# A change to a kernel

A Trainium2 kernel in raw Bass. Each change is traced through the code before it is run; then its result is given, and at the end why.

## The inputs

The reference program's inputs, by name, type and shape:

~~~text
x: float32 [3125, 128]
src: int32 [53125]
dst: int32 [53125]
edge_weight: float32 [53125]
L0_gnn_Wl: float32 [4, 128, 128]
L0_gnn_bl: float32 [4, 128]
L0_gnn_Wr: float32 [4, 128, 128]
L0_gnn_ln_w: float32 [4, 128]
L0_gnn_ln_b: float32 [4, 128]
L1_gnn_W: float32 [128, 128]
L1_gnn_b: float32 [128]
L2_gnn_Wq: float32 [128, 128]
L2_gnn_Wk: float32 [128, 128]
L2_gnn_Wv: float32 [128, 128]
L2_gnn_Wo: float32 [128, 128]
L2_gnn_bo: float32 [128]
L2_gnn_bn1_g: float32 [128]
L2_gnn_bn1_b: float32 [128]
L2_gnn_bn2_g: float32 [128]
L2_gnn_bn2_b: float32 [128]
L2_gnn_W1: float32 [128, 256]
L2_gnn_b1: float32 [256]
L2_gnn_W2: float32 [256, 128]
L2_gnn_b2: float32 [128]
L3_gnn_W: float32 [128, 128]
L3_gnn_b: float32 [128]
~~~

## The kernel

This version passes the check below. Parts that the changes do not touch are left out, as marked.

~~~python
import numpy as np
import concourse.bass as bass
from concourse import mybir
from contextlib import ExitStack, contextmanager
fp32, fp16, bf16, i32 = mybir.dt.float32, mybir.dt.float16, mybir.dt.bfloat16, mybir.dt.int32
ALU = mybir.AluOpType
ACT = mybir.ActivationFunctionType
AX = mybir.AxisListType
N, E, C = 3125, 53125, 128
HEADS, HD = 8, 16
TILE = 125
NT = N // TILE
LANES = 128
CH = -(-E // LANES)
# ... lines 15 to 17 left out
WN = 5
NW = N // WN
# ... lines 20 to 34 left out
BLK = 500
NBLK = N // BLK
EPS = 1e-5
GRP = 4
NG = CH // GRP
VW = C + HEADS
# ... lines 41 to 49 left out
assert max(len(ts) for ts in GTILES) <= 2
FIRST_CHUNK = [min(c for c in range(CH) if t in CTILES[c]) for t in range(NT)]
LAST_CHUNK = [max(c for c in range(CH) if t in CTILES[c]) for t in range(NT)]
FIRST_OF = [c // GRP for c in FIRST_CHUNK]
LAST_OF = [c // GRP for c in LAST_CHUNK]
SPILL = 15
SPRAY = (slice(0, 112), slice(112, TILE))
NORM_BOUND = 56.0
Q_TOP, V_TOP = 14, 7
K_SCALE, Q_SCALE, V_SCALE = 0, 1, 2
ALPHA_LN = 4096.0
LN_BOUND = 11.4
class Steps:
    def __init__(self, eng, sem):
        self.eng, self.sem, self.n, self.base = eng, sem, 0, 0
    def done(self, ins):
        ins.then_inc(self.sem, 1)
        self.n += 1
    def wait(self):
        self.eng.wait_ge(self.sem, self.base + self.n)
    def run(self, ins):
        self.done(ins)
        self.wait()
    @contextmanager
    def loop(self, count, per):
        n0, base0 = self.n, self.base
        with self.eng.Fori(0, count) as i:
            self.base = base0 + i * per
            yield i
            assert self.n - n0 == per, (self.n - n0, per)
        self.base = base0
        self.n = n0 + per * count
def load_registers(nc, engine, row, hi, in_range=None):
    _, vals = nc.values_load_multi_w_load_instructions(row, engines=[engine], min_val=0, max_val=hi,
                                                       skip_runtime_bounds_check_because=in_range)
    return vals
def build(nc, x, src, dst, Wl, bl, Wr, ln_w, ln_b, W1g, b1g, Wq, Wk, Wv, Wo, bo, bn1_g, bn1_b,
          bn2_g, bn2_b, W1, b1, W2, b2, W3g, b3g, out):
    ET = mybir.EngineType
    V, S, G, T = nc.vector, nc.scalar, nc.gpsimd, nc.tensor
    dram = lambda name, shape, dt: nc.dram_tensor(name, shape, dt, kind="Internal").ap()
# ... lines 91 to 98 left out
    counts_d = dram("counts_d", (TILE, (NT - SPILL) * N), fp16)
    ctx = ExitStack()
    with ctx:
        def sb(name, shape, dt, scope=ctx):
            return scope.enter_context(nc.sbuf_tensor(name, shape, dt))
        def sem(name):
            return ctx.enter_context(nc.semaphore(name))
        ps = [ctx.enter_context(nc.psum_tensor(f"bank{i}", [128, 512], fp32)) for i in range(8)]
        ident = sb("ident", [128, 128], fp32)
        alpha = sb("alpha", [128, 8], fp32)
        inv_alpha = sb("inv_alpha", [128, 8], fp32)
        ident_a = sb("ident_a", [128, 5, TILE], bf16)
# ... lines 111 to 113 left out
        att_scale = sb("att_scale", [128, 4], fp32)
# ... lines 115 to 140 left out
        with s1:
# ... lines 142 to 223 left out
            with nc.Block() as block:
# ... lines 225 to 268 left out
                def _(pool):
# ... lines 270 to 298 left out
                def _(dve):
# ... lines 300 to 397 left out
                def _(pe):
# ... lines 399 to 423 left out
        counts_all = sb("counts_all", [128, NT * N + 3], fp16)
        counts = counts_all[0:TILE, 0:NT * N].rearrange("p (s d) -> p s d", s=NT)
        s2 = ExitStack()
        with s2:
# ... lines 428 to 430 left out
            past = t("past", [LANES, WN + 1, NW], fp16)
# ... lines 432 to 472 left out
            with nc.Block() as block:
                @block.sync
                def _(sp):
# ... lines 476 to 479 left out
                def _(pool):
# ... lines 481 to 485 left out
                def _(dve):
# ... lines 487 to 533 left out
                def _(pe):
# ... lines 535 to 590 left out
                def _(act):
# ... lines 592 to 647 left out
        def pipeline(eng, l, early, late, start=None, between=None):
            q = BLK // TILE
            first, second = l % 2, (l + 1) % 2
# ... lines 651 to 678 left out
        counts_back = sem("counts_back")
# ... lines 680 to 684 left out
        bn_area = shared[:, BLK:2 * BLK]
        wkvq = bn_area[:, 0:3 * C].rearrange("p (w c) -> p w c", w=3)
        bcol = bn_area[:, 3 * C:3 * C + 8]
        bst = bn_area[:, 3 * C + 8:3 * C + 8 + (NBLK + 1) * 6].rearrange("p (b s) -> p b s", s=6)
        bmv = bn_area[:, 3 * C + 50:3 * C + 52]
# ... lines 690 to 697 left out
        def layers(ls):
            sl = ExitStack()
            with sl:
# ... lines 701 to 721 left out
                bias = t("bias" + tag, [3, C], fp32)
# ... lines 723 to 733 left out
                with nc.Block() as block:
                    @block.tensor
                    def _(pe):
                        def sums(l, b, nt, p, sources=range(NT)):
                            pin, w = parts[PIN[l]], nt * TILE
                            if sources[0] == 0:
                                wait_before_last(pe, "agg_scaled", l, b)
                            for s in sources:
                                if l > ls[0] and s % q == 0:
                                    pe.wait_ge(w_S("parts_ready"), at("parts_ready", l - 1, s // q, 1))
                                for part in range(2):
                                    last = T.matmul(agg_ps[p][:, 0:w], pin[:, s, part, :], counts[:, s, bass.ds(b * BLK, w)],
                                                    start=(s + part == 0), stop=(s + part == NT))
                            if sources[-1] < NT - 1:
                                return
                            last.then_inc(w_S("agg_done"), 1)
                            if W_SELF[l] is not None:
                                wait_before_last(pe, "xt_copied", l, b)
                                for j in range(nt):
                                    for part in range(2):
                                        last = T.matmul(xt_ps[p][:, j * TILE:(j + 1) * TILE], pin[:, b * q + j, part, :],
                                                        ident_a[0:TILE, min(l, 4), :], start=(part == 0), stop=(part == 1))
                                last.then_inc(w_S("xt_done"), 1)
                        def project(l, b, nt, p):
                            own = W_SELF[l] is not None
                            wait_before_last(pe, "y_free", l, b)
                            pe.wait_ge(layer_in, loaded(l))
                            if own:
                                pe.wait_ge(bias_step, BIAS_STEPS * (ls.index(l) + 1))
                                T.matmul(y_ps[p][0:TILE, 0:nt * C], ones3[:, :],
                                         bias_rows[:, 0:nt, :].rearrange("p j c -> p (j c)"), start=True, stop=False, skip_group_check=True)
                                pe.wait_ge(w_S("xt_copied"), at("xt_copied", l, b, 1))
                            pe.wait_ge(w_S("agg_scaled"), at("agg_scaled", l, b, 1))
                            for j in range(nt):
                                y = y_ps[p][0:TILE, j * C:(j + 1) * C]
                                cols = slice(j * TILE, (j + 1) * TILE)
                                if own:
                                    T.matmul(y, xt_sb[:, cols], wt[:, 1, :], start=False, stop=False, skip_group_check=True)
                                last = T.matmul(y, agg_sb[:, cols], wt[:, 0, :], start=not own, stop=True, skip_group_check=own)
                            last.then_inc(w_S("y_done"), 1)
# ... lines 774 to 797 left out
                        ahead = 4 * q
# ... lines 799 to 803 left out
                    def _(act):
# ... lines 805 to 835 left out
                    def _(dve):
                        st = Steps(dve, w_S("ln_step"))
                        def scale(l, b, nt, p):
# ... lines 839 to 851 left out
                        def finish(l, b, nt, p):
# ... lines 853 to 857 left out
                            def statistics(of, k):
                                for j in range(nt):
                                    last = V.bn_stats(stats[:, j, :], of(j))
                                st.run(last)
                                dve.sem_inc(stats_taken, 1)
                                for j in range(nt):
                                    last = V.bn_aggr(mv[:, j, :], stats[:, j, :])
                                last.then_inc(w_S("stats_ready"), 1)
                                dve.wait_ge(w_S("std_ready"), at("std_ready", l, b, k))
                                st.run(V.reciprocal(rstd[:, 0:nt], std[:, 0:nt]))
# ... lines 868 to 965 left out
                    def _(sp):
                        if ls[0] == 0:
                            sp.dma_start(deg_d.unsqueeze(0), inv_deg[0:1, 0:N]).then_inc(deg_stored, 16)
                        for l in ls:
# ... lines 970 to 977 left out
                            if l < 4:
                                sp.dma_start(lnw[:, :], ln_w[l, :].unsqueeze(0).to_broadcast([TILE, C])).then_inc(layer_in, 16)
                                sp.dma_start(lnb[:, :], ln_b[l, :].unsqueeze(0).to_broadcast([TILE, C])).then_inc(layer_in, 16)
                            if KINDS[l] == "message":
                                for i, w in enumerate((Wk, Wv, Wq)):
                                    sp.dma_start(wkvq[:, i, :], w).then_inc(bn_in, 16)
                                for i, col in enumerate((bn1_g, bn1_b)):
                                    sp.dma_start(bcol[:, i:i + 1], col.unsqueeze(1)).then_inc(bn_in, 16)
                            if l == 0:
# ... lines 987 to 989 left out
                                for rows in SPRAY:
                                    sp.dma_start(counts_d[rows, :], counts_all[rows, SPILL * N:NT * N]).then_inc(counts_saved, 16)
# ... lines 992 to 998 left out
        arena_at = [SPILL * N + 16 - (SPILL * N) % 16]
        def carve(shape, dt=fp32):
            lanes, dims = shape[0], shape[1:]
            n = int(np.prod(dims)) * (1 if dt == fp16 else 2)
# ... lines 1003 to 1014 stand in the diff
        def transposed(pe, out_ps, tiles, nt):
# ... lines 1016 to 1020 left out
        def blocks():
            for b in range(NBLK + 1):
                yield b, b * BLK, min(BLK, N - b * BLK), b * (BLK // TILE), min(BLK, N - b * BLK) // TILE
        def column(ap):
            return ap.unsqueeze(1)
# ... lines 1026 to 1031 stand in the diff
            RING = 3
            DEEP = 3
# ... lines 1034 to 1061 left out
            q_out_done = sem("q_out_done")
# ... lines 1063 to 1075 left out
            away_ready = sem("away_ready")
# ... lines 1077 to 1079 left out
            tile_taken = sem("tile_taken")
# ... lines 1081 to 1087 left out
            gen_added = sem("gen_added")
            arena_at[0] = arena_mid
            s4 = ExitStack()
            with s4:
# ... lines 1092 to 1103 left out
                every = list(blocks())
# ... lines 1105 to 1107 left out
                with nc.Block() as block:
                    @block.sync
                    def _(sp):
# ... lines 1111 to 1121 left out
                    def _(pool):
# ... lines 1123 to 1132 left out
                    def _(pe):
                        pe.wait_ge(w_scaled, 3)
                        for i, (b, d0, w, t0, nt) in enumerate(order):
# ... lines 1136 to 1138 left out
                            for j in range(nt):
                                n = first_tile[i] + j
                                hn = hn_T[i % 2][:, j * TILE:(j + 1) * TILE]
# ... lines 1142 to 1148 left out
                    def _(dve):
# ... lines 1150 to 1178 left out
                    def _(act):
                        act.wait_ge(bn_var, 1)
                        S.activation(bcol[:, 2:3], bmv[:, 1:2], ACT.Sqrt, bias=eps_t[:, 0:1]).then_inc(bn_std, 1)
                        act.wait_ge(bn_ready, 1)
                        def norm(i):
# ... lines 1184 to 1187 left out
                            S.activation(hn_T[i % 2][:, 0:w], ps[2 + i % 2][:, 0:w], ACT.Identity,
                                         scale=bcol[:, 4:5], bias=bcol[:, 5:6]).then_inc(hn_ready, 1)
                        norm(0)
                        for i, (b, d0, w, t0, nt) in enumerate(order):
# ... lines 1192 to 1195 left out
                            for j in range(nt):
                                n = first_tile[i] + j
                                act.wait_ge(qkv_done, n + 1)
                                S.copy(kv_out[i % 2][:, j, :], kv_ps[n % 3][0:TILE, 0:2 * C]).then_inc(kv_copied, 1)
            tile_ps = [ps[4 + i][:, 0:2 * VW].rearrange("p (h c) -> p h c", h=2) for i in range(2)]
            pick_ps = [ps[2], ps[3], ps[1]]
            rel16 = away[:, :, :, :].rearrange("p w k n -> p (w k n)")[:, 0:CH]
# ... lines 1203 to 1208 stand in the diff
                    sp.dma_start(q_d.rearrange("(t p) c -> p t c", p=TILE), Q[:, :, :, :].rearrange("p t h c -> p t (h c)")
                                 ).then_inc(q_out_done, 16)
# ... lines 1211 to 1216 stand in the diff
                def _(pool):
                    wide = windows_spanned(ET.Pool)
# ... lines 1219 to 1228 left out
                    with pool.Else():
                        pool.wait_ge(oh_ready, 1)
                        pool.sem_inc(pool_waits, 1)
                        pool.wait_ge(q_out_done, 16)
                        pool.sem_inc(pool_waits, 1)
                        with pool.Fori(0, CH) as c:
                            pool.wait_ge(gen_added, c * NT + 1)
# ... lines 1236 to 1243 left out
                def _(dve):
# ... lines 1245 to 1249 left out
                    dve.sem_inc(gen_added, 1)
# ... lines 1251 to 1256 left out
                    def low_part(n):
                        dve.wait_ge(hi_part, n + 1)
                        if n >= DEEP:
# ... lines 1260 to 1265 stand in the diff
                                dve.wait_ge(seg_done, n + 1)
                                high, low = (tile_ps[tile % 2][0:TILE, part, :] for part in range(2))
# ... lines 1268 to 1273 stand in the diff
                            one_hots(n)
                        for g in range(NG):
# ... lines 1276 to 1284 left out
                            V.tensor_reduce(out=sums_ps[g % 2], in_=prod[:, :, :].rearrange("p k (h c) -> p (k h) c", h=HEADS),
                                            axis=AX.X, op=ALU.add).then_inc(score_sum, 1)
# ... lines 1287 to 1295 left out
                            V.tensor_tensor(VA[g % 2][:, :, 0:C].rearrange("p k (h c) -> p k h c", h=HEADS),
                                            kv[:, r, :, C:2 * C].rearrange("p k (h c) -> p k h c", h=HEADS),
                                            a_ps[g % 2].unsqueeze(3).to_broadcast([LANES, GRP, HEADS, HD]),
# ... lines 1299 to 1308 stand in the diff
                            q_parts = kv[:, 0, 1, 0:C].bitcast(fp16)
                            V.tensor_tensor(prod[:, 1, :], q_parts[:, 0:C], q_parts[:, C:2 * C], ALU.add).then_inc(gen_q, 1)
# ... lines 1311 to 1314 left out
                            V.tensor_reduce(out=score[0][:, 0:HEADS], in_=prod[:, 0, :].rearrange("p (h c) -> p h c", h=HEADS),
                                            axis=AX.X, op=ALU.add).then_inc(score_sum, 1)
                            dve.wait_ge(score_sum, c + 1)
                            V.tensor_scalar(score[0][:, 0:HEADS], score[0][:, 0:HEADS], 5.0, -5.0, ALU.min, ALU.max).then_inc(gen_score, 1)
# ... lines 1319 to 1322 left out
                            with dve.Fori(0, NT) as w:
                                dve.wait_ge(gen_added, c * NT + w + 1)
                                V.tensor_scalar(oh32, iota_n[:, 0:TILE], rel_all[:, bass.ds(w, 1)], None,
                                                ALU.is_equal).then_inc(gen_oh, 1)
# ... lines 1327 to 1332 stand in the diff
                    wide = windows_spanned(ET.PE)
                    def spread(n):
                        if n:
                            pe.wait_ge(away_ready, n)
                        T.matmul(ps[0][:, :], ident_h[0:NG, n:n + 1].to_broadcast([NG, LANES]), rel_rows[:, :],
                                 start=True, stop=True).then_inc(spread_done, 1)
                    def pick(n):
                        pe.wait_ge(ohT_ready, n + 1)
                        if n >= DEEP:
                            pe.wait_ge(prod_ready, n - DEEP + 1)
# ... lines 1343 to 1350 left out
                    def sums(n):
                        pe.wait_ge(oh_ready, n + 1)
                        pe.wait_ge(hi_part, n + 1)
                        pe.wait_ge(lo_part, n + 1)
                        for w, tile in enumerate(GTILES[n]):
                            if tile >= 2 and n == FIRST_OF[tile]:
                                pe.wait_ge(tile_taken, 2 * (tile - 1))
                            for k in range(GRP):
                                c = n * GRP + k
                                if tile in CTILES[c]:
# ... lines 1361 to 1366 stand in the diff
                            last = T.transpose(ps[1][:, :].bitcast(fp16)[0:NG, k * LANES:(k + 1) * LANES],
                                               rel16.rearrange("p (g k) -> p g k", k=GRP)[:, :, k], ident_h[:, :])
                        last.then_inc(rel_step, 1)
                        pe.wait_ge(rel_step, REL_COPIED)
                        spread(0)
                        for n in range(DEEP):
# ... lines 1373 to 1392 stand in the diff
                    def distances(n):
# ... lines 1394 to 1397 left out
                        for w in range(nw):
                            last = S.activation(away[0:TILE, w, :, :].rearrange("p k n -> p (k n)"), ps[0][0:TILE, :], ACT.Abs,
                                                bias=lane_bias[0:TILE, w:w + 1])
                        last.then_inc(away_ready, 1)
                    def turned_one_hots(n):
                        act.wait_ge(away_ready, n + 1)
                        if n >= DEEP:
                            act.wait_ge(qe_done, n - DEEP + 1)
                        nw = len(GTILES[n])
                        flat = lambda tile: tile.rearrange("p w k n -> p (w k n)")
                        S.activation(flat(ohT[n % DEEP][:, 0:nw, :, :]), flat(away[0:TILE, 0:nw, :, :]), ACT.Relu,
                                     bias=lane_bias[0:TILE, 2:3], scale=-1.0).then_inc(ohT_ready, 1)
                    def high_part(n):
                        act.wait_ge(va_ready, n + 1)
# ... lines 1412 to 1417 stand in the diff
                        for n in range(DEEP):
                            distances(n)
                            turned_one_hots(n)
                        for g in range(NG):
# ... lines 1422 to 1427 left out
                                act.wait_ge(lo_part, g - 1)
# ... lines 1429 to 1452 stand in the diff
            res = shared[0:TILE, BLK:BLK + 4 * C].rearrange("p (t c) -> p t c", c=C)
            w3 = w1[:, 0:C]
            bias = carve([3, C])
            bias_rest = carve([3, C])
            bias_part = carve([3, 3, C // 2]).bitcast(bf16)
            bias_row = carve([3, C // 2]).bitcast(bf16)
            bias_rows = t("bias_rows6", [3, BLK // TILE, C], bf16)
            ones3 = inv_deg[0:3, N:N + (TILE + 1) // 2].bitcast(bf16)[:, 0:TILE]
# ... lines 1461 to 1482 stand in the diff
            bn2_ready = sem("bn2_ready")
# ... lines 1484 to 1486 left out
            ff_done = sem("ff_done")
# ... lines 1488 to 1492 left out
            u_step = sem("u_step")
# ... lines 1494 to 1506 stand in the diff
                        sp.wait_ge(SEMS["z_ready"], at("z_ready", 5, b, 1))
                        sp.dma_start(out[d0:d0 + w, :].rearrange("(t p) c -> p t c", p=TILE),
                                     xn[:, t0:t0 + nt, :]).then_inc(SEMS["out_done"], 16)
# ... lines 1510 to 1522 stand in the diff
                            pe.wait_ge(hid_copied, b)
                        for j in range(2):
                            last = T.matmul(ps[4 + j][:, 0:w], w1[:, j * C:(j + 1) * C], hn[:, 0:w], start=True, stop=True)
                        last.then_inc(hid_done, 1)
                    def held_product(s, n):
                        for part in range(2):
                            last = T.matmul(ps[n][:, 0:BLK], x2[:, s, part, :], counts[:, s, n * BLK:(n + 1) * BLK],
                                            start=(s + part == 0), stop=(s + part == NT))
                        return last
                    def held_sums(t0, nt):
                        pe.wait_ge(x2_new, t0 // (BLK // TILE) + 1)
# ... lines 1534 to 1555 stand in the diff
                        if b < NBLK:
                            hidden(b + 1, every[b + 1][2])
# ... lines 1558 to 1560 left out
                        for j in range(nt):
                            y = ps[6 + b % 2][0:TILE, j * C:(j + 1) * C]
# ... lines 1563 to 1576 stand in the diff
                                for part in range(2):
                                    last = T.matmul(ps[n - HELD][:, 0:w], x2[:, s, part, :], counts[:, s, d0:d0 + w],
# ... lines 1579 to 1586 left out
                    def project(n, nt):
                        wait_before_last(pe, "y_free", 5, n)
                        T.matmul(ps[6 + n % 2][0:TILE, 0:nt * C], ones3,
                                 bias_rows[:, 0:nt, :].rearrange("p j c -> p (j c)"), start=True, stop=False, skip_group_check=True)
                        pe.wait_ge(SEMS["xt_copied"], at("xt_copied", 5, n, 1))
                        pe.wait_ge(SEMS["agg_scaled"], at("agg_scaled", 5, n, 1))
                        for j in range(nt):
                            y = ps[6 + n % 2][0:TILE, j * C:(j + 1) * C]
                            cols = slice(j * TILE, (j + 1) * TILE)
                            T.matmul(y, hid[n % 2][:, 1, cols], w3, start=False, stop=False, skip_group_check=True)
                            last = T.matmul(y, hid[n % 2][:, 0, cols], w3, start=False, stop=True, skip_group_check=True)
                        last.then_inc(SEMS["y_done"], 1)
# ... lines 1599 to 1604 stand in the diff
                        if n:
                            project(n - 1, every[n - 1][4])
# ... lines 1607 to 1633 stand in the diff
                        if b >= 2:
                            act.wait_ge(ff_done, b - 1)
# ... lines 1636 to 1641 left out
                    def high_part(b, t0, nt):
                        act.wait_ge(u_normed, b + 1)
                        S.activation(x2[:, t0:t0 + nt, 0, :], xn[:, t0:t0 + nt, :], ACT.Copy, scale=ALPHA_LN).then_inc(hi_ready, 1)
                    for b, d0, w, t0, nt in every:
# ... lines 1646 to 1652 left out
                        S.activation(std[:, 0:nt], mv[:, 0:nt, 1], ACT.Sqrt, bias=eps_t[0:TILE, 0:1]).then_inc(u_std, 1)
                    high_part(NBLK, NBLK * BLK // TILE, NT - NBLK * BLK // TILE)
                    def take_own(n, w):
                        act.wait_ge(SEMS["xt_done"], at("xt_done", 5, n, 1))
                        wait_before_last(act, "y_done", 5, n)
                        S.copy(hid[n % 2][:, 1, 0:w], ps[4 + n % 2][:, 0:w]).then_inc(SEMS["xt_copied"], 1)
                    take_own(0, BLK)
                    for n, d0, w, t0, nt in every:
                        if n < NBLK:
                            take_own(n + 1, every[n + 1][2])
                        act.wait_ge(SEMS["stats_ready"], at("stats_ready", 5, n, 1))
# ... lines 1664 to 1678 stand in the diff
                    V.memset(ones3, 1.0)
                    bias_st.run(V.tensor_copy(part[0], bias))
                    bias_st.run(V.tensor_tensor(bias_rest, bias, part[0], ALU.subtract))
# ... lines 1682 to 1685 left out
                    for i in (1, 2):
                        bias_st.run(V.scalar_tensor_tensor(bias_row[:, :], part[i], ident[0:3, i:i + 1], bias_row[:, :],
# ... lines 1688 to 1705 stand in the diff
                        V.scalar_tensor_tensor(x2[:, t0:t0 + nt, 1, :], xn[:, t0:t0 + nt, :], ALPHA_LN,
                                               x2[:, t0:t0 + nt, 0, :], ALU.mult, ALU.subtract).then_inc(x2_new, 1)
                    for b, d0, w, t0, nt in blocks():
                        u_, r_ = xn[:, t0:t0 + nt, :], res[:, 0:nt, :]
                        u_st.run(V.tensor_tensor(r_, x2[:, t0:t0 + nt, 0, :], x2[:, t0:t0 + nt, 1, :], ALU.add))
                        dve.wait_ge(ff_done, b + 1)
                        V.scalar_tensor_tensor(u_, r_, 1.0 / ALPHA_LN,
                                               ps[6 + b % 2][0:TILE, 0:nt * C].rearrange("p (j c) -> p j c", c=C),
                                               ALU.mult, ALU.add).then_inc(u_ready, 1)
# ... lines 1715 to 1730 left out
                    def scale(n, d0, w):
# ... lines 1732 to 1753 left out
                    every = list(blocks())
# ... lines 1755 to 1774 left out
~~~

## The check

Each version is built for the chip and then run in the instruction-level simulator with its race detector on. The run must end, and the outputs must be finite and agree with the reference within bounds. A version can fail by a data race, a semaphore race, a deadlock, NaN or inf, wrong values, a read of memory that it has not written, or a refusal by the build. The simulator fills memory that was never written with NaN and refuses most reads of bytes that still belong to an earlier tile.

## Change 1, to the kernel above

~~~diff
--- before.py
+++ after.py
@@ -1003,12 +1003,15 @@
             view = counts_all[0:lanes, arena_at[0]:arena_at[0] + n]
             view = view if dt == fp16 else view.bitcast(dt)
             arena_at[0] += n + (-n) % 16
-            assert arena_at[0] <= NT * N + 3
+            assert arena_at[0] <= ARENA_END
             names = "abcde"[:len(dims)]
             if len(dims) == 1:
                 return view
             return view.rearrange(f"p ({' '.join(names)}) -> p {' '.join(names)}", **{k: d for k, d in zip(names, dims)})
-        Q = carve([TILE, NT, 2, C], fp16)
+        ARENA_END = NT * N - NT * 2 * C - (NT * N) % 16
+        turned_area = counts_all[:, ARENA_END:ARENA_END + NT * 2 * C]
+        Q = turned_area[0:TILE, :].rearrange("p (t h c) -> p t h c", h=2, c=C)
+        h2T = turned_area.bitcast(fp32).rearrange("p (t c) -> p t c", c=C)[:, :, 0:TILE]
         acc = carve([TILE, NT, VW])
         arena_mid = arena_at[0]
         x2 = parts[1]
@@ -1026,6 +1029,20 @@
         wo = sb("wo", [C, C], fp32)
         bcol6 = sb("bcol6", [C, 11], fp32)
         cols_in = sem("cols_in")
+        w1 = sb("w1", [C, 2 * C], fp32)
+        w2 = sb("w2", [C, 2, C], fp32)
+        bst2 = bn_area[:, 0:NT * 6].rearrange("p (t s) -> p t s", s=6)
+        wvT = bn_area[:, NT * 6:NT * 6 + TILE]
+        rden = bn_area[0:TILE, NT * 6 + TILE:NT * 6 + TILE + HEADS]
+        b2_added = sem("b2_added")
+        rden_step = sem("rden_step")
+        wv_ready = sem("wv_ready")
+        wvt_done = sem("wvt_done")
+        wvt_copied = sem("wvt_copied")
+        h2_done = sem("h2_done")
+        h2_copied = sem("h2_copied")
+        h2_stats = sem("h2_stats")
+        ff_in = sem("ff_in")
         s5 = ExitStack()
         with s5:
             t = lambda name, shape, dt: sb(name, shape, dt, s5)
@@ -1203,6 +1220,12 @@
             a_ps = [ps[7][:, 32 * i:32 * i + 32].rearrange("p (k h) -> p k h", h=HEADS) for i in range(2)]
             def windows_spanned(engine):
                 return load_registers(nc, engine, flags[0:1, 0:4], NT)[1]
+            TURN_AT = {LAST_OF[t] + 5: t for t in range(NT) if LAST_OF[t] + 6 < NG}
+            PROJECT_AT = {LAST_OF[t] + 6: t for t in range(NT) if LAST_OF[t] + 6 < NG}
+            STATS_AT = {LAST_OF[t] + 7: t for t in range(NT) if LAST_OF[t] + 7 < NG}
+            LATE = [t for t in range(NT) if LAST_OF[t] + 6 >= NG]
+            assert len(PROJECT_AT) + len(LATE) == NT and not set(TURN_AT) & set(PROJECT_AT)
+            turn_ps, project_ps = ps[0][:, 0:TILE], ps[0][:, LANES:LANES + TILE]
             with nc.Block() as block:
                 @block.sync
                 def _(sp):
@@ -1211,6 +1234,8 @@
                     sp.dma_start(wo[:, :], Wo).then_inc(cols_in, 16)
                     for i, col in ((0, bn2_g), (1, bn2_b), (7, bo), (8, b1[0:C]), (9, b1[C:2 * C]), (10, b2)):
                         sp.dma_start(bcol6[:, i:i + 1], column(col)).then_inc(cols_in, 16)
+                    sp.dma_start(w1[:, :], W1).then_inc(ff_in, 16)
+                    sp.dma_start(w2[:, :, :], W2.rearrange("(j f) c -> f j c", j=2)).then_inc(ff_in, 16)
                     sp.wait_ge(cols_in, 16 * 7)
                     sp.wait_ge(q_out_done, 16)
                 @block.gpsimd
@@ -1260,6 +1285,16 @@
                             dve.wait_ge(seg_done, n - DEEP + 1)
                         V.tensor_tensor(VAp[n % DEEP][:, 1, :, :], VA[n % 2][:, :, :], VAp[n % DEEP][:, 0, :, :],
                                         ALU.subtract).then_inc(lo_part, 1)
+                    rden_st = Steps(dve, rden_step)
+                    def divide(tile):
+                        rden_st.run(V.tensor_scalar(rden, acc[:, tile, C:VW], 1e-20, att_scale[0:TILE, V_SCALE:V_SCALE + 1],
+                                                    ALU.max, ALU.mult))
+                        rden_st.run(V.reciprocal(rden, rden))
+                        wv = acc[:, tile, 0:C].rearrange("p (h c) -> p h c", h=HEADS)
+                        V.tensor_tensor(wv, wv, rden.unsqueeze(2).to_broadcast([TILE, HEADS, HD]), ALU.mult).then_inc(wv_ready, 1)
+                    def statistics(tile):
+                        dve.wait_ge(h2_copied, tile + 1)
+                        V.bn_stats(bst2[:, tile, :], h2T[:, tile, :]).then_inc(h2_stats, 1)
                     def take_tiles(n):
                         for tile in range(NT):
                             if LAST_OF[tile] == n:
@@ -1268,6 +1303,10 @@
                                 V.tensor_copy(acc[:, tile, :], high).then_inc(tile_taken, 1)
                                 dve.wait_ge(tile_taken, 2 * tile + 1)
                                 V.tensor_tensor(acc[:, tile, :], acc[:, tile, :], low, ALU.add).then_inc(tile_taken, 1)
+                                dve.wait_ge(tile_taken, 2 * tile + 2)
+                                divide(tile)
+                    dve.wait_ge(cols_in, 16 * 7)
+                    V.tensor_tensor(bcol6[:, 7:8], bcol6[:, 7:8], bcol6[:, 10:11], ALU.add).then_inc(b2_added, 1)
                     with dve.If(wide <= 1):
                         V.tensor_copy(rel16, reldst[:, 0:CH]).then_inc(rel_step, 1)
                         for n in range(AHEAD):
@@ -1299,10 +1338,15 @@
                                             ALU.mult).then_inc(va_ready, 1)
                             if g >= 3:
                                 take_tiles(g - 3)
+                            if g in STATS_AT:
+                                statistics(STATS_AT[g])
                         low_part(NG - 1)
                         for n in range(NG - 3, NG):
                             take_tiles(n)
+                        for tile in range(len(STATS_AT), NT):
+                            statistics(tile)
                     with dve.Else():
+                        rden_st.n = 0
                         dve.sem_inc(oh_ready, 1)
                         with dve.Fori(0, CH) as c:
                             dve.wait_ge(gen_in, (c + 1) * 32)
@@ -1327,6 +1371,11 @@
                                 dve.wait_ge(gen_seg, c * NT + w + 1)
                                 V.tensor_tensor(acc[:, bass.ds(w, 1), :], acc[:, bass.ds(w, 1), :],
                                                 ps[4][0:TILE, 0:VW].unsqueeze(1), ALU.add).then_inc(gen_added, 1)
+                        dve.wait_ge(gen_added, CH * NT + 1)
+                        for tile in range(NT):
+                            divide(tile)
+                        for tile in range(NT):
+                            statistics(tile)
                 @block.tensor
                 def _(pe):
                     pe.wait_ge(att_consts, 1)
@@ -1361,6 +1410,18 @@
                                     last = T.matmul(tile_ps[tile % 2], oh16[:, n % OHS, k, w * TILE:w * TILE + LANES],
                                                     VAp[n % DEEP][:, :, k, :], start=(c == FIRST_CHUNK[tile]), stop=(c == LAST_CHUNK[tile]))
                         last.then_inc(seg_done, 1)
+                    def turn(tile):
+                        pe.wait_ge(wv_ready, tile + 1)
+                        if tile:
+                            pe.wait_ge(h2_copied, tile)
+                        T.transpose(turn_ps, acc[:, tile, 0:C], ident[0:TILE, 0:TILE]).then_inc(wvt_done, 1)
+                    def project(tile):
+                        pe.wait_ge(wvt_copied, tile + 1)
+                        T.matmul(project_ps, wo[:, :], wvT, start=True, stop=False)
+                        for part in range(2):
+                            last = T.matmul(project_ps, x2[:, tile, part, :], ident_a[0:TILE, 4, :], start=False, stop=(part == 1))
+                        last.then_inc(h2_done, 1)
+                    pe.wait_ge(cols_in, 16 * 7)
                     with pe.If(wide <= 1):
                         pe.wait_ge(rel_step, REL_CAST)
                         for k in range(GRP):
@@ -1373,20 +1434,41 @@
                             spread(n + 1)
                             pick(n)
                         for g in range(NG):
-                            if g + DEEP + 1 < NG:
-                                spread(g + DEEP + 1)
-                            if g >= 2:
+                            ahead = g + DEEP + 1
+                            if g in TURN_AT or g in PROJECT_AT:
+                                pe.wait_ge(away_ready, min(ahead, NG))
+                                if g in TURN_AT:
+                                    turn(TURN_AT[g])
+                                else:
+                                    project(PROJECT_AT[g])
                                 sums(g - 2)
+                                if ahead < NG:
+                                    if g in TURN_AT:
+                                        pe.wait_ge(wvt_copied, TURN_AT[g] + 1)
+                                    else:
+                                        pe.wait_ge(h2_copied, PROJECT_AT[g] + 1)
+                                    spread(ahead)
+                            else:
+                                if ahead < NG:
+                                    spread(ahead)
+                                if g >= 2:
+                                    sums(g - 2)
                             if g + DEEP < NG:
                                 pick(g + DEEP)
                         sums(NG - 2)
                         sums(NG - 1)
+                        for tile in LATE:
+                            turn(tile)
+                            project(tile)
                     with pe.Else():
                         with pe.Fori(0, CH) as c:
                             with pe.Fori(0, NT) as w:
                                 pe.wait_ge(gen_oh, c * NT + w + 1)
                                 T.matmul(ps[4][0:TILE, 0:VW], oh32, VA[0][:, 0, :], start=True,
                                          stop=True).then_inc(gen_seg, 1)
+                        for tile in range(NT):
+                            turn(tile)
+                            project(tile)
                 @block.scalar
                 def _(act):
                     wide = windows_spanned(ET.Activation)
@@ -1412,6 +1494,14 @@
                         if n >= DEEP:
                             act.wait_ge(seg_done, n - DEEP + 1)
                         S.copy(VAp[n % DEEP][:, 0, :, :], VA[n % 2][:, :, :]).then_inc(hi_part, 1)
+                    def copy_turned(tile):
+                        act.wait_ge(wvt_done, tile + 1)
+                        S.copy(wvT, turn_ps).then_inc(wvt_copied, 1)
+                    def copy_projected(tile):
+                        act.wait_ge(h2_done, tile + 1)
+                        S.activation(h2T[:, tile, :], project_ps, ACT.Identity, bias=bcol6[:, 7:8]).then_inc(h2_copied, 1)
+                    act.wait_ge(b2_added, 1)
+                    act.wait_ge(q_out_done, 16)
                     with act.If(wide <= 1):
                         act.wait_ge(rel_step, REL_TURNED)
                         S.copy(rel_rows[:, :], ps[1][:, :].bitcast(fp16)[0:NG, 0:GRP * LANES]).then_inc(rel_step, 1)
@@ -1429,24 +1519,29 @@
                             by_head = score[g % 2][:, :].rearrange("p (k h) -> p k h", h=HEADS)
                             S.activation(a_ps[g % 2], by_head, ACT.Exp)
                             S.activation(VA[g % 2][:, :, C:VW], by_head, ACT.Exp).then_inc(a_ready, 1)
+                            if g in TURN_AT:
+                                copy_turned(TURN_AT[g])
+                            if g in PROJECT_AT:
+                                copy_projected(PROJECT_AT[g])
                             if g + DEEP < NG:
                                 turned_one_hots(g + DEEP)
                         high_part(NG - 1)
+                        for tile in LATE:
+                            copy_turned(tile)
+                            copy_projected(tile)
                     with act.Else():
                         with act.Fori(0, CH) as c:
                             act.wait_ge(gen_score, c + 1)
                             S.activation(VA[0][:, 0, C:VW], score[0][:, 0:HEADS], ACT.Exp).then_inc(gen_a, 1)
+                        for tile in range(NT):
+                            copy_turned(tile)
+                            copy_projected(tile)
         arena_at[0] = arena_mid
         s6 = ExitStack()
         with s6:
             t = lambda name, shape, dt: sb(name, shape, dt, s6)
-            wvT = [carve([C, BLK]) for _ in range(2)]
             rows0 = parts_all[0][:, :, :, :].rearrange("p t h c -> p (t h c)").bitcast(fp32)
-            h2T = rows0[:, NT * C - N - 3:NT * C - 3]
             xn = rows0[0:TILE, :].rearrange("p (t c) -> p t c", c=C)
-            rden = carve([TILE, NT, HEADS])
-            w1 = t("w1", [C, 2 * C], fp32)
-            w2 = t("w2", [C, 2, C], fp32)
             hn = shared[:, 0:BLK]
             hid = [t(f"hid{i}", [C, 2, BLK], fp32) for i in range(2)]
             HELD = 4
@@ -1461,22 +1556,12 @@
             fin_in = sem("fin_in")
             bias_step = sem("bias_step6")
             x2_new = sem("x2_new")
-            bst = t("bst6", [C, NBLK + 1, 6], fp32)
             bmv = t("bmv6", [C, 2], fp32)
             bcol = bcol6
-            b2_added = sem("b2_added")
             stats = t("stats6", [TILE, 4, 6], fp32)
             mv = t("mv6", [TILE, 4, 2], fp32)
             stds = t("stds6", [TILE, 2, 4], fp32)
             std, rstd = stds[:, 0, :], stds[:, 1, :]
-            ff_in = sem("ff_in")
-            rden_step = sem("rden_step")
-            wv_ready = sem("wv_ready")
-            wvt_done = sem("wvt_done")
-            wvt_copied = sem("wvt_copied")
-            h2_done = sem("h2_done")
-            h2_copied = sem("h2_copied")
-            h2_stats = sem("h2_stats")
             bn2_step = sem("bn2_step")
             bn2_var = sem("bn2_var")
             bn2_std = sem("bn2_std")
@@ -1494,13 +1579,18 @@
             with nc.Block() as block:
                 @block.sync
                 def _(sp):
-                    sp.dma_start(w1[:, :], W1).then_inc(ff_in, 16)
-                    sp.dma_start(w2[:, :, :], W2.rearrange("(j f) c -> f j c", j=2)).then_inc(ff_in, 16)
                     sp.dma_start(bias, b3g.unsqueeze(0).to_broadcast([3, C])).then_inc(fin_in, 16)
-                    sp.wait_ge(h2_copied, NBLK + 1)
+                    def bring_back(first, past):
+                        for rows in SPRAY:
+                            sp.dma_start(counts_all[rows, first * N:past * N],
+                                         counts_d[rows, (first - SPILL) * N:(past - SPILL) * N]).then_inc(counts_back, 16)
                     sp.wait_ge(bias_step, BIAS_STEPS)
-                    for rows in SPRAY:
-                        sp.dma_start(counts_all[rows, SPILL * N:NT * N], counts_d[rows, :]).then_inc(counts_back, 16)
+                    bring_back(SPILL, NT - 3)
+                    for k in range(3):
+                        tile_end = (NT - 2 + k) * N
+                        held = -(-(tile_end - ARENA_END) // (2 * C))
+                        sp.wait_ge(ff_done, min(-(-held * TILE // BLK), NBLK + 1))
+                        bring_back(NT - 3 + k, NT - 2 + k)
                     sp.wait_ge(hid_done, NBLK + 1)
                     sp.dma_start(w3, wt_d[:, 9, :]).then_inc(fin_in, 16)
                     for b, d0, w, t0, nt in blocks():
@@ -1510,13 +1600,6 @@
                     sp.wait_ge(SEMS["out_done"], at("out_done", 5, NBLK, 16))
                 @block.tensor
                 def _(pe):
-                    def turn(b, nt, t0):
-                        pe.wait_ge(wv_ready, b + 1)
-                        if b >= 2:
-                            pe.wait_ge(wvt_copied, b - 1)
-                        for j in range(nt):
-                            last = T.transpose(ps[b % 2][:, j * TILE:(j + 1) * TILE], acc[:, t0 + j, 0:C], ident[0:TILE, 0:TILE])
-                        last.then_inc(wvt_done, 1)
                     def hidden(b, w):
                         pe.wait_ge(hn2_ready, b + 1)
                         if b:
@@ -1534,22 +1617,11 @@
                         for s in range(t0, t0 + nt):
                             if s == SPILL:
                                 pe.wait_ge(counts_back, 32)
+                            if s >= NT - 3:
+                                pe.wait_ge(counts_back, 32 * (s - NT + 5))
                             for n in range(HELD):
                                 held_product(s, n)
                     every = list(blocks())
-                    turn(0, 4, 0)
-                    for b, d0, w, t0, nt in every:
-                        if b < NBLK:
-                            turn(b + 1, every[b + 1][4], every[b + 1][3])
-                        pe.wait_ge(wvt_copied, b + 1)
-                        if b >= 2:
-                            pe.wait_ge(h2_copied, b - 1)
-                        for j in range(nt):
-                            o = ps[2 + b % 2][:, j * TILE:(j + 1) * TILE]
-                            T.matmul(o, wo[:, :], wvT[b % 2][:, j * TILE:(j + 1) * TILE], start=True, stop=False)
-                            for part in range(2):
-                                last = T.matmul(o, x2[:, t0 + j, part, :], ident_a[0:TILE, 4, :], start=False, stop=(part == 1))
-                        last.then_inc(h2_done, 1)
                     pe.wait_ge(ff_in, 32)
                     hidden(0, BLK)
                     for b, d0, w, t0, nt in every:
@@ -1563,14 +1635,13 @@
                             cols = slice(j * TILE, (j + 1) * TILE)
                             T.matmul(y, hid[b % 2][:, 0, cols], w2[:, 0, :], start=True, stop=False)
                             T.matmul(y, hid[b % 2][:, 1, cols], w2[:, 1, :], start=False, stop=False)
-                            last = T.matmul(y, h2T[:, d0 + j * TILE:d0 + (j + 1) * TILE], ident[:, :], start=False, stop=True)
+                            last = T.matmul(y, h2T[:, t0 + j, :], ident[:, :], start=False, stop=True)
                         last.then_inc(ff_done, 1)
                         if b >= 2:
                             held_sums(every[b - 2][3], BLK // TILE)
                     def stage(n, b, d0, w, t0, nt):
                         if n < HELD:
-                            for s in range(every[NBLK - 1][3], NT):
-                                last = held_product(s, n)
+                            last = held_product(NT - 1, n)
                         else:
                             pe.wait_ge(SEMS["agg_scaled"], at("agg_scaled", 5, n - HELD, 1))
                             for s in range(NT):
@@ -1599,6 +1670,8 @@
                     pe.wait_ge(fin_in, 32)
                     pe.wait_ge(bias_step, BIAS_STEPS)
                     pe.wait_ge(u_ready, NBLK + 1)
+                    held_sums(every[NBLK - 1][3], BLK // TILE)
+                    pe.wait_ge(counts_back, 32 * 4)
                     pe.wait_ge(x2_new, NBLK + 1)
                     for n in range(NBLK + 1):
                         stage(n, *every[n])
@@ -1607,27 +1680,15 @@
                     project(NBLK, every[NBLK][4])
                 @block.scalar
                 def _(act):
-                    act.wait_ge(b2_added, 1)
                     every = list(blocks())
-                    def copy_turned(b, w):
-                        act.wait_ge(wvt_done, b + 1)
-                        if b >= 2:
-                            act.wait_ge(h2_done, b - 1)
-                        S.copy(wvT[b % 2][:, 0:w], ps[b % 2][:, 0:w]).then_inc(wvt_copied, 1)
-                    copy_turned(0, BLK)
-                    for b, d0, w, t0, nt in every:
-                        if b < NBLK:
-                            copy_turned(b + 1, every[b + 1][2])
-                        act.wait_ge(h2_done, b + 1)
-                        S.activation(h2T[:, d0:d0 + w], ps[2 + b % 2][:, 0:w], ACT.Identity, bias=bcol[:, 7:8]).then_inc(h2_copied, 1)
                     act.wait_ge(bn2_var, 1)
                     S.activation(bcol[:, 2:3], bmv[:, 1:2], ACT.Sqrt, bias=eps_t[:, 0:1]).then_inc(bn2_std, 1)
                     act.wait_ge(bn2_ready, 1)
-                    act.wait_ge(h2_copied, NBLK + 1)
                     def norm(b, d0, w):
                         if b:
                             act.wait_ge(hid_done, b)
-                        S.activation(hn[:, 0:w], h2T[:, d0:d0 + w], ACT.Identity, scale=bcol[:, 4:5],
+                        S.activation(hn[:, 0:w].rearrange("p (t c) -> p t c", c=TILE),
+                                     h2T[:, d0 // TILE:(d0 + w) // TILE, :], ACT.Identity, scale=bcol[:, 4:5],
                                      bias=bcol[:, 5:6]).then_inc(hn2_ready, 1)
                     def relu(b, w):
                         act.wait_ge(hid_done, b + 1)
@@ -1664,15 +1725,14 @@
                         S.activation(std[:, 0:nt], mv[:, 0:nt, 1], ACT.Sqrt, bias=eps_t[0:TILE, 0:1]).then_inc(SEMS["std_ready"], 1)
                 @block.vector
                 def _(dve):
-                    V.tensor_tensor(bcol[:, 7:8], bcol[:, 7:8], bcol[:, 10:11], ALU.add).then_inc(b2_added, 1)
-                    st = Steps(dve, rden_step)
-                    st.run(V.tensor_scalar(rden[:, :, :], acc[:, 0:NT, C:VW], 1e-20, att_scale[0:TILE, V_SCALE:V_SCALE + 1],
-                                           ALU.max, ALU.mult))
-                    st.run(V.reciprocal(rden[:, :, :], rden[:, :, :]))
-                    for b, d0, w, t0, nt in blocks():
-                        wv = acc[:, t0:t0 + nt, 0:C].rearrange("p t (h c) -> p t h c", h=HEADS)
-                        V.tensor_tensor(wv, wv, rden[:, t0:t0 + nt, :].unsqueeze(3).to_broadcast([TILE, nt, HEADS, HD]),
-                                        ALU.mult).then_inc(wv_ready, 1)
+                    V.bn_aggr(bmv[:, :], bst2.rearrange("p t s -> p (t s)")).then_inc(bn2_var, 1)
+                    dve.wait_ge(bn2_var, 1)
+                    dve.wait_ge(bn2_std, 1)
+                    bn_st = Steps(dve, bn2_step)
+                    bn_st.run(V.reciprocal(bcol[:, 3:4], bcol[:, 2:3]))
+                    bn_st.run(V.tensor_tensor(bcol[:, 4:5], bcol[:, 3:4], bcol[:, 0:1], ALU.mult))
+                    bn_st.run(V.tensor_tensor(bcol[:, 6:7], bmv[:, 0:1], bcol[:, 4:5], ALU.mult))
+                    V.tensor_tensor(bcol[:, 5:6], bcol[:, 1:2], bcol[:, 6:7], ALU.subtract).then_inc(bn2_ready, 1)
                     dve.wait_ge(fin_in, 16)
                     bias_st = Steps(dve, bias_step)
                     part = [bias_part[:, i, :] for i in range(3)]
@@ -1688,18 +1748,6 @@
                                                            ALU.mult, ALU.add))
                     bias_st.run(V.tensor_copy(bias_rows[:, :, :], bias_row[:, :].unsqueeze(1).to_broadcast([3, BLK // TILE, C])))
                     assert bias_st.n == BIAS_STEPS
-                    for b, d0, w, t0, nt in blocks():
-                        dve.wait_ge(h2_copied, b + 1)
-                        V.bn_stats(bst[:, b, :], h2T[:, d0:d0 + w]).then_inc(h2_stats, 1)
-                    dve.wait_ge(h2_stats, NBLK + 1)
-                    V.bn_aggr(bmv[:, :], bst[:, :, :].rearrange("p b s -> p (b s)")).then_inc(bn2_var, 1)
-                    dve.wait_ge(bn2_var, 1)
-                    dve.wait_ge(bn2_std, 1)
-                    bn_st = Steps(dve, bn2_step)
-                    bn_st.run(V.reciprocal(bcol[:, 3:4], bcol[:, 2:3]))
-                    bn_st.run(V.tensor_tensor(bcol[:, 4:5], bcol[:, 3:4], bcol[:, 0:1], ALU.mult))
-                    bn_st.run(V.tensor_tensor(bcol[:, 6:7], bmv[:, 0:1], bcol[:, 4:5], ALU.mult))
-                    V.tensor_tensor(bcol[:, 5:6], bcol[:, 1:2], bcol[:, 6:7], ALU.subtract).then_inc(bn2_ready, 1)
                     u_st = Steps(dve, u_step)
                     def low_part(b, t0, nt):
                         dve.wait_ge(hi_ready, b + 1)
~~~

### Trace

1. The diff, in order.
- `carve` is capped at `ARENA_END`. `Q` and the new `h2T` both view `turned_area` at the end of `counts_all`.
- `w1`, `w2` and many semaphores move out. `bst2`, `wvT` and `rden` lie in `bn_area`.
- Tables `TURN_AT`, `PROJECT_AT`, `STATS_AT` and `LATE` appear. `turn_ps` and `project_ps` lie in `ps[0]`.
- SP loads `w1` and `w2` in the attention block, on `ff_in`.
- DVE gains `divide`, `statistics` and the `b2_added` add. PE gains `turn` and `project`. ACT gains `copy_turned` and `copy_projected`. Both branches of the `If` receive them.
- In the last block the old turn, project and stats loops go. SP restores the counts in four `bring_back` calls on `counts_back`. PE waits on it at 32, 64, 96 and 128, and `held_sums` for tiles 20 to 23 moves after `u_ready`.

2. Arena sizes. NT*N = 78125, remainder 13 mod 16, so `ARENA_END` = 78125 - 6400 - 13 = 71712. `turned_area` is 71712:78112, inside 78128 columns. `acc` takes 6800 from 46880 and ends at 53680, leaving 18032 for later carves, against 18048 before. The total of those carves is left out, and only an exactly full arena would trip the assert.

3. Does `h2T` destroy a live `Q`? Each tile of either view is 512 bytes at the same place. Tile t of `h2T` is written around trip LAST_OF[t]+6. PE's last pick of tile t is issued at trip LAST_OF[t]-3. ACT waits `h2_done`, incremented by a later matmul of the same PE, and matmuls complete in program order (the Trainium skill, "TensorE: Matmul & The Clock Gate"). The DMA that reads `Q` is covered by `act.wait_ge(q_out_done, 16)`. Closed.

4. `bn_area`. `bst2` is columns 0:150, `wvT` 150:275, `rden` 275:283. The `wkvq` and `bcol` users shown are in the earlier block. `wvT` is rewritten only after `wvt_done` of the next tile, which PE issues behind the projection that read it. In the last block `res` overlaps `bst2`, but DVE waits `bn2_var` after `bn_aggr` and before its `r_` writes. Every bn_stats record covers 125 elements, 25 records in all. Closed in the `wide <= 1` branch.

5. Can bank 0 collide? At g in `TURN_AT`, PE waits `away_ready >= min(g+4, NG)`. Spreads 0..g+3 have then been read by ACT. The transpose follows, then `sums(g - 2)` in other banks, then `wvt_copied`, and only then `spread(g+4)`. At `PROJECT_AT`, the projection waits `wvt_copied` and the next spread waits `h2_copied`. When no spread remains, `project` and the next `turn` carry those waits. No pair is left unordered.

6. Is there a cycle? `turn` at LAST_OF+5 needs `wv_ready`, from DVE trip LAST_OF+3. That needs `seg_done` = LAST_OF+1, issued by PE at trip LAST_OF+2. ACT's copy at trip g follows scores for g, whose pick was issued at g-3. `sums(g - 2)` stands before the blocking wait. `statistics` comes a trip after the projection. LATE tiles run after `sums(NG - 1)`, and DVE takes the tiles before its remaining statistics. The printed lines show no cycle; lines 1422 to 1427 are left out.

7. Steps and weights. `rden_st.run` waits after each of its two operations, and the multiply increments `wv_ready` before PE reads `acc`. Else resets `n` to 0, correct because only one branch runs. `cols_in` receives 7 DMAs, 112, waited in full. `ff_in` receives two, and PE waits 32. `b2_added` gates ACT. Closed in the `wide <= 1` branch.

8. Does restoration overwrite `h2T` too early? Batch 1 restores 46875:68750, below 71712, after `bias_step`. For k=0: end 71875, held = 1, `ff_done >= 1`. For k=1: end 75000, 3288/256 gives 13 tiles, 1625/500 gives 4, covering 16 tiles. For k=2: end 78125, held 26, wait 7, all blocks. ACT's norm reads precede `ff_done` through `hn2_ready`. Data overwrite is safe.

9. What do PE's waits on `counts_back` establish? Each `bring_back` issues two DMAs with `.then_inc(counts_back, 16)`. SP waits only on `ff_done` between batches, never on `counts_back`. Batch 1 targets total 32, batch 2 64, batch 3 96, batch 4 128.
PE's first wait is at s == 15, inside `held_sums(12, 4)`, called at b = 5 after the sixth `ff_done`. Before it, SP may pass `ff_done >= 1` and issue batch 2, and pass `ff_done >= 4` and issue batch 3. Nothing says batch 1 has landed by then.

10. Could queue order close step 9? The Trainium skill, "DMA: Bandwidth & Descriptors", states that completion is not FIFO per issuing engine, and that two in-flight DMAs sharing a semaphore can let a wait pass before the first has landed. With batches 1, 2 and 3 in flight, up to 96 increments can arrive and any 32 meet `pe.wait_ge(counts_back, 32)`. The product may then read `counts[:, 15]` before restoration.

11. Do the later waits repeat it? At s = 22 the value is 32*(22-25+5) = 64, and at s = 23 it is 96. Batch 4 is released by `ff_done >= 7`, before these waits. So 64 and 96 can be met by batch 3 or 4 increments. Only the final 128 names all of them. The old code had one batch of two and waited for its whole total. By contrast, `fin_in` is staged safely: the `w3` DMA follows `bias_step`, which follows the wait for 16.

12. Moved sums. `held_sums` for tiles 20 to 23, then `held_product(24, n)` with 24+1 = NT giving stop, keeps each tile once in banks 0 to 3. Coverage is complete.

13. Weighing. Attention-side additions have closing waits in the `wide <= 1` branch. The intermediate `counts_back` waits are ambiguous because later DMAs are not ordered after those waits or after the earlier completions. This structure exists on every schedule, while an actual stale read is only possible on some. The forecast is a semaphore race on `counts_back`, first at the wait for 32.

Verdict before the run: it fails with a semaphore race (chance of passing: 22 in 100).

### Result

The version failed with a semaphore race.

~~~text
SemaphoreRace: PE (I-17428) waits for semaphore $167 counts_back >= 32, which can be met by SP (I-17163) (incremented it to 16), SP (I-17164) (incremented it to 32) and also by SP (I-17169) (incremented it to 80), SP (I-17170) (incremented it to 96): on hardware the wait may pass after either.
~~~

## Trying a fix

Steps 9 to 11 found this: PE's `counts_back >= 32` counts batch 1, SP's increments to 16 and 32, while SP's increments to 80 and 96 are batch 3. SP must see each batch land before issuing the next, which also cures the waits for 64 and 96.

~~~diff
--- before.py
+++ after.py
@@ -1591,4 +1591,5 @@
                         held = -(-(tile_end - ARENA_END) // (2 * C))
                         sp.wait_ge(ff_done, min(-(-held * TILE // BLK), NBLK + 1))
+                        sp.wait_ge(counts_back, 32 * (k + 1))
                         bring_back(NT - 3 + k, NT - 2 + k)
                     sp.wait_ge(hid_done, NBLK + 1)
~~~

SP now waits for 32, 64 and 96 before batches 2, 3 and 4, so every later increment follows those that PE's wait counts. Each total is reached by DMAs already issued, and batch 1 needs only `bias_step`, so no cycle arises. No space or new semaphore is used. The remaining risk is a second fault hidden behind the first, in the shared arena, bank 0 or the left-out lines; the recounted totals make a pass likelier. Chance of passing: 80 in 100.

The patched version passed the check.

The run confirms that the added `sp.wait_ge(counts_back, 32 * (k + 1))` cures the reported race at 32 and leaves none at 64 or 96, and the check found no second fault behind it; the patched version was not run on a chip. "SP must see each batch land before issuing the next" is too strong: one semaphore per batch would also do. The patch gives up only the overlap between batches. The split restore stays.

## Why change 1 failed

The Trainium skill's "DMA: Bandwidth & Descriptors" gives the rule that decides: completion is not FIFO per issuing engine, so DMAs in flight on one semaphore can satisfy a wait meant for an earlier one. Before the change, one batch of two DMAs was issued and its full count awaited.

On a chip, `counts[:, 15]` could be read before restoration, while it holds arena data such as `acc`; this was not run.

The trace in hindsight. The forecast was right. Steps 9 and 10 decided it, and both hold. The result settles the doubt over the wait for 32. The fault that step 11 finds at 64 and 96 was not reached by the message, and the patched version has neither, since SP's added wait covers both. Step 2 left the carve total open and step 6 left lines 1422 to 1427 open; the patched version, which shares those lines, built and ran to the end.

To carry over. When one DMA restore is split into batches on a shared semaphore, and a consumer waits for an intermediate total, check that every later batch is ordered after that wait or after the landing of the batches that it counts; otherwise give each batch its own semaphore. A wait on another semaphore gives that order only if the count it waits for is reached after one of these. `ff_done >= 1` and `ff_done >= 4` are reached before PE's wait for 32, and do not show that batch 1 has landed.
